# A change to a kernel

A Trainium2 kernel in raw Bass. Each change is traced through the code before it is run; then its result is given, and at the end why.

## The inputs

The reference program's inputs, by name, type and shape:

~~~text
dense_ctx: float32 [2048, 16]
ids: int32 [2048, 39]
tbl_0: float32 [125000, 64]
tbl_1: float32 [1000, 64]
tbl_2: float32 [1250, 64]
tbl_3: float32 [1000, 64]
tbl_4: float32 [125000, 64]
tbl_5: float32 [125000, 64]
tbl_6: float32 [1250, 64]
tbl_7: float32 [12500, 64]
tbl_8: float32 [12500, 64]
tbl_9: float32 [12500, 64]
tbl_10: float32 [1000, 64]
tbl_11: float32 [1250, 64]
tbl_12: float32 [1000, 64]
tbl_13: float32 [12500, 64]
tbl_14: float32 [12500, 64]
tbl_15: float32 [1250, 64]
tbl_16: float32 [1000, 64]
tbl_17: float32 [12500, 64]
tbl_18: float32 [1250, 64]
tbl_19: float32 [1000, 64]
tbl_20: float32 [1000, 64]
tbl_21: float32 [1000, 64]
tbl_22: float32 [1250, 64]
tbl_23: float32 [1000, 64]
tbl_24: float32 [1000, 64]
tbl_25: float32 [12500, 64]
tbl_26: float32 [1250, 64]
tbl_27: float32 [1000, 64]
tbl_28: float32 [1000, 64]
tbl_29: float32 [1000, 64]
tbl_30: float32 [1000, 64]
tbl_31: float32 [1000, 64]
tbl_32: float32 [1000, 64]
tbl_33: float32 [1000, 64]
tbl_34: float32 [1250, 64]
tbl_35: float32 [12500, 64]
tbl_36: float32 [1000, 64]
tbl_37: float32 [1000, 64]
tbl_38: float32 [1000, 64]
W_top1: float32 [757, 512]
b_top1: float32 [512]
W_top2: float32 [512, 256]
b_top2: float32 [256]
W_top3: float32 [256, 1]
~~~

## The kernel

This version passes the check below.

~~~python
from contextlib import ExitStack
import concourse.bass as bass
from concourse import mybir
ALU = mybir.AluOpType
ACT = mybir.ActivationFunctionType
AX = mybir.AxisListType
F32 = mybir.dt.float32
BF16 = mybir.dt.bfloat16
F32R = mybir.dt.float32r
I32 = mybir.dt.int32
FIRST = 0
P = 128
BATCH = 2048
CHUNK = 512
CHUNKS = BATCH // CHUNK
TILES = CHUNK // P
DIM = 64
FIELDS = 39
DENSE = 16
VOCAB = [125000, 1000, 1250, 1000, 125000, 125000, 1250, 12500, 12500, 12500, 1000, 1250, 1000, 12500, 12500,
         1250, 1000, 12500, 1250, 1000, 1000, 1000, 1250, 1000, 1000, 12500, 1250, 1000, 1000, 1000, 1000,
         1000, 1000, 1000, 1250, 12500, 1000, 1000, 1000]
SHELVES = 125
SPLIT = 112
W8, W10, WMID = 8, 10, 100
F8 = [f for f in range(FIELDS) if VOCAB[f] == SHELVES * W8]
F10 = [f for f in range(FIELDS) if VOCAB[f] == SHELVES * W10]
EARLY = F8 + F10
LARGE = [f for f in range(FIELDS) if VOCAB[f] > SHELVES * WMID]
MIDDLE = [f for f in range(FIELDS) if VOCAB[f] == SHELVES * WMID]
NMID = 2
LATE = LARGE + MIDDLE
ORDER = EARLY + LATE
NE, NL = len(EARLY), len(LATE)
NFETCH = NL - NMID
NHOT = NE + NMID
LANE = 32
PER_GROUP = P // LANE
GROUPS = NE // PER_GROUP
GROUP_W = [W8 if ORDER[g * PER_GROUP] in F8 else W10 for g in range(GROUPS)]
G8 = GROUP_W.count(W8)
BATCHES = [(0, 3), (3, G8), (G8, GROUPS)]
PARTS = 3
RE, RL = PARTS * NE, PARTS * NL
PIECE = 25
PIECES = WMID // PIECE
STAGES = 4
PAIRS = FIELDS * (FIELDS - 1) // 2
EARLY_PAIRS = NE * (NE - 1) // 2
KCH = 6
KROWS = [P, P, EARLY_PAIRS - 2 * P, P, P, PAIRS - EARLY_PAIRS + DENSE - 2 * P]
H1, H2 = 512, 256
M1, M2 = H1 // P, H2 // P
ROUND = 12582912.0
QR_ROWS = CHUNKS * NHOT
C_PART, C_J8, C_J10, C_INV, C_OFF, C_NEGW = range(6)
O_SUM = 0
O_E1 = O_SUM + GROUPS * RE
O_E2 = O_E1 + KCH * P
O_L1 = O_E2 + 3 * P
O_L2 = O_L1 + P
O_ID = O_L2 + 3 * P
O_SLOT = O_ID + P
NCONST = O_SLOT + WMID
MID_TILES = min(TILES, CHUNK // (NMID * WMID))
MID_STEPS = {1: [0], 2: [0, 2], 4: [0, 2, 4, 6]}[TILES // MID_TILES]
GROUP_STEPS = [7, 9, 11, 13, 15, 17, 19]
SUM_STEPS = GROUP_STEPS[1:] + [21]
ROW_STEPS = {2: 2, 3: 3}
NEXT_ROW_STEPS = {0: 15, 1: 23}
PIECE_STEPS = [12, 15, 18, 20, 22]
ZRING = 3
def build_tower(nc, ids_rows, ids_cols, dense_t, tab8, tab10, late_tables, w1, w2, columns, fconst, bconst, out):
    assert EARLY_PAIRS <= 3 * P and sum(KROWS) == w1.shape[0] and QR_ROWS <= P
    with ExitStack() as ctx:
        def sb(name, shape, dt):
            return ctx.enter_context(nc.sbuf_tensor(name, shape, dt))
        def ps(name):
            return ctx.enter_context(nc.psum_tensor(name, [P, CHUNK], F32))
        def sem(name):
            return ctx.enter_context(nc.semaphore(name))
        shelf_dram = nc.dram_tensor("shelf_scratch", (CHUNKS, NHOT, CHUNK), BF16, kind="Internal").ap()
        slot_dram = nc.dram_tensor("slot_scratch", (CHUNKS, NHOT, CHUNK), BF16, kind="Internal").ap()
        fc = sb("fc", [P, 6], F32)
        bc = sb("bc", [P, NCONST], BF16)
        shelf_h = sb("shelf_h", [QR_ROWS, CHUNK], BF16)
        slot_h = sb("slot_h", [QR_ROWS, CHUNK], BF16)
        idc = sb("idc", [P, CHUNKS * TILES * NL], I32)
        idx = sb("idx", [P, TILES, NL], I32)
        mid_shelf = sb("mid_shelf", [P, CHUNKS * TILES, NMID], F32)
        mid_slot = sb("mid_slot", [P, CHUNKS * TILES * NMID], F32)
        stage = sb("stage", [P, STAGES, PER_GROUP * W10 * DIM], F32)
        tsum = sb("tsum", [P, NE, W10], F32)
        trest = sb("trest", [P, NE, W10], F32)
        tparts = sb("tparts", [P, NE, LANE], BF16)
        msum = sb("msum", [P, NMID, WMID], F32)
        mrest = sb("mrest", [P, NMID, WMID], F32)
        mparts = sb("mparts", [P, NMID, PARTS, WMID], BF16)
        shelf_b = sb("shelf_b", [P, NHOT, CHUNK], BF16)
        slot_b = sb("slot_b", [P, GROUPS, CHUNK], BF16)
        onehot = sb("onehot", [P, NHOT, CHUNK], BF16)
        picked = sb("picked", [P, GROUPS, CHUNK], BF16)
        mid_picked = sb("mid_picked", [P, MID_TILES * NMID, WMID], F32)
        rows = sb("rows", [P, TILES, NL, DIM], F32)
        rsum = sb("rsum", [P, TILES, NL], F32)
        rrest = sb("rrest", [P, 2, TILES, NL], F32)
        rparts = sb("rparts", [P, TILES, PARTS, NL], BF16)
        s_early = sb("s_early", [RE, CHUNK], BF16)
        s_late = sb("s_late", [RL, CHUNK], BF16)
        factor = sb("factor", [P, CHUNK], F32)
        z = sb("z", [P, CHUNK], F32)
        idr = factor[0:QR_ROWS, :].bitcast(I32)
        shelf_f = z[0:QR_ROWS, :]
        z_hi = sb("z_hi", [P, ZRING, CHUNK], F32R)
        z_lo = sb("z_lo", [P, ZRING, CHUNK], F32R)
        dense = sb("dense", [DENSE, CHUNK], F32)
        w1_hi = sb("w1_hi", [P, KCH, H1], F32R)
        w1_lo = sb("w1_lo", [P, KCH, H1], F32R)
        w2_sb = sb("w2_sb", [P, M1, H2], F32)
        cols = sb("cols", [P, 2 * M2 + M1], F32)
        w3_sb, b1_sb, b2_sb = cols[:, 0:M2], cols[:, M2:M2 + M1], cols[:, M2 + M1:]
        hidden = sb("hidden", [P, M1 + M2, CHUNK], F32)
        w1_raw = hidden
        h1, h2 = hidden[:, 0:M1, :], hidden[:, M1:, :]
        y_sb = sb("y_sb", [1, CHUNK], F32)
        look = ps("look")
        early = ps("early")
        pa = ps("pa")
        pb = ps("pb")
        ph = [ps(f"ph{m}") for m in range(M1)]
        FIRST_BANKS = [look, ph[3]]
        SPREAD_BANKS = ph[0:3]
        sum_w = bc[:, O_SUM:O_E1].rearrange("p (g s) -> p g s", g=GROUPS)
        ident = bc[:, O_ID:O_ID + P]
        slots = bc[:, O_SLOT:NCONST]
        ids_in = sem("ids_in")
        consts_in = sem("consts_in")
        bconst_in = sem("bconst_in")
        idc_in = sem("idc_in")
        dense_in = sem("dense_in")
        w1_in = sem("w1_in")
        w2_in = sem("w2_in")
        w1_rounded = sem("w1_rounded")
        w1_split = sem("w1_split")
        stage_in = [sem(f"stage_in{i}") for i in range(STAGES)]
        stage_summed = sem("stage_summed")
        shelf_calc = sem("shelf_calc")
        shelf_spread = sem("shelf_spread")
        shelf_copied = sem("shelf_copied")
        shelf_ready = sem("shelf_ready")
        slot_ready = sem("slot_ready")
        mid_calc = sem("mid_calc")
        scratch_shelf = sem("scratch_shelf")
        scratch_slot = sem("scratch_slot")
        shelf_in = [sem(f"shelf_in{g}") for g in range(GROUPS + 1)]
        slot_in = [sem(f"slot_in{n}") for n in range(PER_GROUP)]
        zeroed = sem("zeroed")
        table_split = sem("table_split")
        tparts_ready = sem("tparts_ready")
        mid_split = sem("mid_split")
        mparts_ready = sem("mparts_ready")
        onehot_ready = sem("onehot_ready")
        mid_onehot_ready = sem("mid_onehot_ready")
        looked_up = sem("looked_up")
        picked_ready = sem("picked_ready")
        mid_looked_up = sem("mid_looked_up")
        mid_ready = sem("mid_ready")
        idx_ready = sem("idx_ready")
        rows_in = [sem(f"rows_in{t}") for t in range(TILES)]
        rows_summed = [sem(f"rows_summed{t}") for t in range(TILES)]
        row_split = sem("row_split")
        rparts_ready = sem("rparts_ready")
        early_acc = sem("early_acc")
        early_ready = sem("early_ready")
        late_acc = sem("late_acc")
        late_ready = sem("late_ready")
        selected = sem("selected")
        factor_ready = sem("factor_ready")
        z_product = sem("z_product")
        dense_placed = sem("dense_placed")
        z_hi_ready = sem("z_hi_ready")
        z_lo_ready = sem("z_lo_ready")
        h1_acc = sem("h1_acc")
        h1_ready = sem("h1_ready")
        h2_acc = sem("h2_acc")
        h2_ready = sem("h2_ready")
        y_acc = sem("y_acc")
        y_ready = sem("y_ready")
        y_out = sem("y_out")
        block = ctx.enter_context(nc.Block())
        @block.sync
        def _(sp):
            sp.dma_start(idr[:, :], ids_rows).then_inc(ids_in, 16)
            sp.dma_start(fc[:, :], fconst).then_inc(consts_in, 16)
            def to_stage(use, n, src):
                if use >= STAGES:
                    sp.wait_ge(stage_summed, use - STAGES + 1)
                for a, b in ((0, SPLIT), (SPLIT, SHELVES)):
                    sp.dma_start(stage[a:b, use % STAGES, 0:n], src[a:b, :]).then_inc(stage_in[use % STAGES], 16)
            def load_group(g):
                n = PER_GROUP * GROUP_W[g] * DIM
                to_stage(g, n, tab8[:, g * n:(g + 1) * n] if g < G8 else tab10[:, (g - G8) * n:(g - G8 + 1) * n])
            def load_shelves(c, first, last):
                for g in range(first, last):
                    a, b = g * PER_GROUP, min((g + 1) * PER_GROUP, NHOT)
                    sp.dma_start(shelf_b[:, a:b, :],
                                 shelf_dram[bass.ds(c, 1), a:b, :].rearrange("c f n -> c (f n)").partition_broadcast(P)
                                 ).then_inc(shelf_in[g], 16)
            def load_slots(c):
                for lane in range(PER_GROUP):
                    sp.dma_start(slot_b[lane * LANE:(lane + 1) * LANE, :, :],
                                 slot_dram[bass.ds(c, 1), 0:NE, :].rearrange("c (g l) n -> l c g n", l=PER_GROUP)[lane]
                                 .partition_broadcast(LANE)).then_inc(slot_in[lane], 16)
            load_group(0)
            load_group(1)
            sp.wait_ge(slot_ready, 1)
            sp.dma_start(slot_dram.rearrange("c f n -> (c f) n"), slot_h[:, :]).then_inc(scratch_slot, 16)
            load_group(2)
            sp.dma_start(shelf_dram.rearrange("c f n -> (c f) n"), shelf_h[:, :]).then_inc(scratch_shelf, 16)
            sp.wait_ge(scratch_slot, 16)
            load_slots(0)
            for g in range(3, GROUPS):
                load_group(g)
            a = 0
            for k in range(KCH):
                for r0, r1 in ((0, SPLIT), (SPLIT, KROWS[k])):
                    sp.dma_start(w1_raw[r0:r1, k, :], w1[a + r0:a + r1, :]).then_inc(w1_in, 16)
                a += KROWS[k]
            sp.dma_start(w2_sb[:, :, :], w2.rearrange("(k p) n -> p k n", p=P)).then_inc(w2_in, 16)
            sp.wait_ge(scratch_shelf, 16)
            sp.wait_ge(onehot_ready, GROUPS)
            load_shelves(1, 0, 3)
            sp.wait_ge(picked_ready, GROUPS)
            load_slots(1)
            sp.wait_ge(rows_in[TILES - 1], 16 * NL)
            load_shelves(1, 3, GROUPS + 1)
            for i in range(NMID):
                for q in range(PIECES):
                    src = late_tables[NFETCH + i].rearrange("(q r) d -> q (r d)", q=SHELVES)
                    to_stage(GROUPS + i * PIECES + q, PIECE * DIM, src[:, q * PIECE * DIM:(q + 1) * PIECE * DIM])
            with sp.Fori(2, CHUNKS) as c:
                sp.wait_ge(onehot_ready, c * GROUPS)
                load_shelves(c, 0, GROUPS)
                sp.wait_ge(mid_onehot_ready, c - 1)
                load_shelves(c, GROUPS, GROUPS + 1)
                sp.wait_ge(picked_ready, c * GROUPS)
                load_slots(c)
        @block.gpsimd
        def _(pool):
            pool.dma_start(idc[:, :], ids_cols).then_inc(idc_in, 16)
            pool.wait_ge(idc_in, 16)
            def fetch(c, t, fields):
                pool.tensor_copy(idx[:, t, 0:fields], idc[:, bass.ds((c * TILES + t) * NL, fields)]
                                 ).then_inc(idx_ready, 1)
                pool.wait_ge(idx_ready, c * TILES + t + 1)
                pool.nop(nofuse=True)
                for k in range(fields):
                    pool.indirect_dma_start(rows[:, t, k, :], None, late_tables[k],
                                            bass.IndirectOffsetOnAxis(ap=idx[:, t, k:k + 1], axis=0)
                                            ).then_inc(rows_in[t], 16)
            for t in range(TILES):
                fetch(0, t, NL)
            with pool.Fori(1, CHUNKS) as c:
                for t in range(TILES):
                    pool.wait_ge(rows_summed[t], c)
                    fetch(c, t, NFETCH)
        def rows_landed(c, first):
            return 16 * NL if first else 16 * NL + 16 * NFETCH * c
        @block.vector
        def _(dve):
            dve.wait_ge(ids_in, 16)
            dve.wait_ge(consts_in, 16)
            dve.tensor_scalar(shelf_f[:, :], idr[:, :], fc[0:QR_ROWS, C_INV:C_INV + 1],
                              fc[0:QR_ROWS, C_OFF:C_OFF + 1], ALU.mult, ALU.add).then_inc(shelf_calc, 1)
            dve.wait_ge(shelf_calc, 1)
            dve.tensor_scalar(shelf_h[:, :], shelf_f[:, :], ROUND, ROUND, ALU.add,
                              ALU.subtract).then_inc(shelf_ready, 1)
            dve.wait_ge(shelf_ready, 1)
            dve.scalar_tensor_tensor(out=slot_h[:, :], in0=shelf_h[:, :], scalar=fc[0:QR_ROWS, C_NEGW:C_NEGW + 1],
                                     in1=idr[:, :], op0=ALU.mult, op1=ALU.add).then_inc(slot_ready, 1)
            dve.memset(tparts[:, :, :], 0.0).then_inc(zeroed, 1)
            dve.wait_ge(idc_in, 16)
            mid_ids = idc[:, :].rearrange("p (t k) -> p t k", k=NL)[:, :, NFETCH:NL]
            dve.tensor_scalar(mid_shelf[:, :, :], mid_ids, 1.0 / WMID, 0.5 / WMID - 0.5, ALU.mult,
                              ALU.add).then_inc(mid_calc, 1)
            dve.wait_ge(mid_calc, 1)
            dve.tensor_scalar(mid_shelf[:, :, :], mid_shelf[:, :, :], ROUND, ROUND, ALU.add,
                              ALU.subtract).then_inc(mid_calc, 1)
            dve.wait_ge(mid_calc, 2)
            dve.scalar_tensor_tensor(out=mid_slot[:, :].rearrange("p (t k) -> p t k", k=NMID),
                                     in0=mid_shelf[:, :, :], scalar=-float(WMID), in1=mid_ids, op0=ALU.mult,
                                     op1=ALU.add).then_inc(mid_calc, 1)
            def split(value, rest, part, calc, base, done):
                dve.tensor_copy(part(0), value).then_inc(calc, 1)
                dve.wait_ge(calc, base + 1)
                dve.tensor_tensor(rest(0), value, part(0), ALU.subtract).then_inc(calc, 1)
                dve.wait_ge(calc, base + 2)
                dve.tensor_copy(part(1), rest(0)).then_inc(calc, 1)
                dve.wait_ge(calc, base + 3)
                dve.tensor_tensor(rest(1), rest(0), part(1), ALU.subtract).then_inc(calc, 1)
                dve.wait_ge(calc, base + 4)
                dve.tensor_copy(part(2), rest(1)).then_inc(done, 1)
            def sum_stage(use, n, o):
                dve.wait_ge(stage_in[use % STAGES], 32 * (use // STAGES + 1))
                dve.tensor_reduce(o, stage[0:SHELVES, use % STAGES, 0:n * DIM].rearrange("p (r d) -> p r d", d=DIM),
                                  AX.X, ALU.add).then_inc(stage_summed, 1)
            def onehots(c, g):
                a, b = g * PER_GROUP, min((g + 1) * PER_GROUP, NHOT)
                if c is FIRST:
                    dve.wait_ge(shelf_copied, b)
                else:
                    dve.wait_ge(shelf_in[g], 16 * c)
                dve.tensor_scalar(onehot[0:SHELVES, a:b, :], shelf_b[0:SHELVES, a:b, :],
                                  fc[0:SHELVES, C_PART:C_PART + 1], None, ALU.is_equal
                                  ).then_inc(onehot_ready if g < GROUPS else mid_onehot_ready, 1)
            def pick(c, g, bank):
                if g == 0:
                    for lane in range(PER_GROUP):
                        dve.wait_ge(slot_in[lane], 16 * (c + 1))
                dve.wait_ge(looked_up, c * GROUPS + g + 1)
                j = C_J8 if GROUP_W[g] == W8 else C_J10
                dve.scalar_tensor_tensor(out=picked[:, g, :], in0=slot_b[:, g, :], scalar=fc[:, j:j + 1],
                                         in1=bank[:, :], op0=ALU.is_equal, op1=ALU.mult).then_inc(picked_ready, 1)
            def pick_middle(c, r):
                dve.wait_ge(mid_looked_up, (c - 1) * (TILES // MID_TILES) + r + 1)
                if r == 0:
                    dve.wait_ge(mid_calc, 3)
                else:
                    dve.wait_ge(mid_ready, ((c - 1) * TILES + r * MID_TILES) * NMID)
                for n in range(MID_TILES):
                    t = r * MID_TILES + n
                    for i in range(NMID):
                        at = n * NMID + i
                        dve.scalar_tensor_tensor(out=mid_picked[:, at, :], in0=slots,
                                                 scalar=mid_slot[:, bass.ds((c * TILES + t) * NMID + i, 1)],
                                                 in1=look[:, at * WMID:(at + 1) * WMID], op0=ALU.is_equal,
                                                 op1=ALU.mult, accum_out=rsum[:, t, NFETCH + i:NFETCH + i + 1]
                                                 ).then_inc(mid_ready, 1)
            def sum_rows(c, t, first):
                n = NL if first else NFETCH
                dve.wait_ge(rows_in[t], rows_landed(c, first))
                dve.tensor_reduce(rsum[:, t, 0:n], rows[:, t, 0:n, :], AX.X, ALU.add).then_inc(rows_summed[t], 1)
            def split_rows(c, first):
                for t in range(TILES):
                    dve.wait_ge(rows_summed[t], c + 1)
                if not first:
                    dve.wait_ge(mid_ready, c * TILES * NMID)
                split(rsum[:, :, :], lambda i: rrest[:, i, :, :], lambda i: rparts[:, :, i, :], row_split, 4 * c,
                      rparts_ready)
            def multiply(c, k):
                if not (k == 0 and c is FIRST):
                    dve.wait_ge(z_lo_ready, c * KCH + k)
                dve.wait_ge(factor_ready, c * KCH + k + 1)
                dve.tensor_tensor(z[0:KROWS[k], :], factor[0:KROWS[k], :], pb[0:KROWS[k], :],
                                  ALU.mult).then_inc(z_product, 1)
            def remainder(c, k):
                dve.wait_ge(z_hi_ready, c * KCH + k + 1)
                dve.tensor_tensor(z_lo[0:KROWS[k], k % ZRING, :], z[0:KROWS[k], :],
                                  z_hi[0:KROWS[k], k % ZRING, :].bitcast(F32), ALU.subtract).then_inc(z_lo_ready, 1)
            for n, (a, b) in enumerate(BATCHES):
                w = GROUP_W[a]
                for g in range(a, b):
                    sum_stage(g, PER_GROUP * w, tsum[0:SHELVES, g * PER_GROUP:(g + 1) * PER_GROUP, 0:w])
                    if n == 0:
                        onehots(FIRST, g)
                    if g == a and n == 1:
                        for later in range(b - 2, GROUPS):
                            onehots(FIRST, later)
                    if g == a and n > 0:
                        for done in range(*BATCHES[n - 1]):
                            pick(0, done, FIRST_BANKS[done % 2])
                dve.wait_ge(stage_summed, b)
                if n == 0:
                    dve.wait_ge(zeroed, 1)
                fa, fb = a * PER_GROUP, b * PER_GROUP
                split(tsum[0:SHELVES, fa:fb, 0:w], lambda i: (trest, tsum)[i][0:SHELVES, fa:fb, 0:w],
                      lambda i: tparts[0:SHELVES, fa:fb, i * w:(i + 1) * w], table_split, 4 * n, tparts_ready)
            for g in range(*BATCHES[-1]):
                pick(0, g, FIRST_BANKS[g % 2])
            def split_w1(k):
                dve.wait_ge(w1_rounded, k + 1)
                dve.tensor_tensor(w1_lo[0:KROWS[k], k, :], w1_raw[0:KROWS[k], k, :],
                                  w1_hi[0:KROWS[k], k, :].bitcast(F32), ALU.subtract).then_inc(w1_split, 1)
            split_w1(0)
            sum_rows(0, 0, True)
            multiply(FIRST, 0)
            split_w1(1)
            remainder(0, 0)
            sum_rows(0, 1, True)
            multiply(0, 1)
            split_w1(2)
            remainder(0, 1)
            def sum_middle(n):
                i, q = divmod(n, PIECES)
                sum_stage(GROUPS + n, PIECE, msum[0:SHELVES, i, q * PIECE:(q + 1) * PIECE])
                if q == PIECES - 1:
                    dve.wait_ge(stage_summed, GROUPS + n + 1)
                    split(msum[0:SHELVES, i, :], lambda n: (mrest, msum)[n][0:SHELVES, i, :],
                          lambda n: mparts[0:SHELVES, i, n, :], mid_split, 4 * i, mparts_ready)
            def step(c, first=False, last=False):
                if not first:
                    for g in range(0, 0 if last else 3):
                        onehots(c + 1, g)
                    multiply(c, 0)
                    for g in range(3, 3 if last else 4):
                        onehots(c + 1, g)
                    remainder(c, 0)
                    for g in range(4, 4 if last else 6):
                        onehots(c + 1, g)
                    multiply(c, 1)
                    for g in range(6, 6 if last else 7):
                        onehots(c + 1, g)
                    remainder(c, 1)
                for k in range(KCH):
                    if first and k >= 1 and k + 2 < KCH:
                        split_w1(k + 2)
                    for m in range(M1):
                        at = k * M1 + m
                        if not last:
                            if at == 4 and first:
                                onehots(c + 1, 0)
                            if at in GROUP_STEPS:
                                g = GROUP_STEPS.index(at)
                                if g + 1 < GROUPS and first:
                                    onehots(c + 1, g + 1)
                                pick(c + 1, g, look)
                            if at == 18:
                                onehots(c + 1, GROUPS)
                        if m == {1: 1}.get(k, 1) and 0 < k < KCH - 1:
                            remainder(c, k + 1)
                        for t in ROW_STEPS:
                            if at == ROW_STEPS[t]:
                                sum_rows(c, t, first)
                        for t in NEXT_ROW_STEPS:
                            if at == NEXT_ROW_STEPS[t] and not last:
                                sum_rows(c + 1, t, False)
                        if at in MID_STEPS and not first:
                            pick_middle(c, MID_STEPS.index(at))
                        if at == 3:
                            split_rows(c, first)
                        if first and at in PIECE_STEPS:
                            sum_middle(PIECE_STEPS.index(at))
                    if k < 4:
                        multiply(c, k + 2)
                for n in range(len(PIECE_STEPS), NMID * PIECES if first else 0):
                    sum_middle(n)
            step(0, first=True)
            with dve.Fori(1, CHUNKS - 1) as c:
                step(c)
            step(CHUNKS - 1, last=True)
        @block.scalar
        def _(act):
            act.dma_start(bc[:, :], bconst).then_inc(bconst_in, 16)
            act.dma_start(dense[:, :], dense_t[:, 0:CHUNK]).then_inc(dense_in, 16)
            act.dma_start(cols[:, :], columns).then_inc(w2_in, 16)
            for f in range(NE):
                act.wait_ge(shelf_spread, f + 1)
                act.copy(shelf_b[:, f, :], SPREAD_BANKS[f % 3][:, :]).then_inc(shelf_copied, 1)
            act.wait_ge(w1_in, 16 * 2 * KCH)
            for k in range(KCH):
                act.copy(w1_hi[0:KROWS[k], k, :], w1_raw[0:KROWS[k], k, :]).then_inc(w1_rounded, 1)
            def round_z(c, k, last=False):
                act.wait_ge(selected, c * KCH + k + 1)
                act.copy(factor[0:KROWS[k], :], pa[0:KROWS[k], :]).then_inc(factor_ready, 1)
                act.wait_ge(z_product, c * KCH + k + 1)
                if k == KCH - 1:
                    act.wait_ge(dense_in, 16 * (c + 1))
                    act.copy(z[0:DENSE, :], dense[:, :]).then_inc(dense_placed, 1)
                    act.wait_ge(dense_placed, c + 1)
                    if not last:
                        act.dma_start(dense[:, :], dense_t[:, bass.ds((c + 1) * CHUNK, CHUNK)]).then_inc(dense_in, 16)
                act.copy(z_hi[0:KROWS[k], k % ZRING, :], z[0:KROWS[k], :]).then_inc(z_hi_ready, 1)
            act.wait_ge(early_acc, 1)
            act.copy(s_early[:, :], early[0:RE, :]).then_inc(early_ready, 1)
            act.wait_ge(w2_in, 32)
            round_z(0, 0)
            round_z(0, 1)
            def step(c, first=False, last=False):
                for k in range(KCH):
                    if k == 1:
                        act.wait_ge(late_acc, c + 1)
                        act.copy(s_late[:, :], look[0:RL, :]).then_inc(late_ready, 1)
                    if k < 4:
                        round_z(c, k + 2, last)
                for m in range(M1):
                    if m == M2 and not last:
                        act.wait_ge(early_acc, c + 2)
                        act.copy(s_early[:, :], early[0:RE, :]).then_inc(early_ready, 1)
                    act.wait_ge(h1_acc, c * M1 + m + 1)
                    act.activation(h1[:, m, :], ph[m][:, :], ACT.Relu, bias=b1_sb[:, m:m + 1]).then_inc(h1_ready, 1)
                if not last:
                    round_z(c + 1, 0)
                    round_z(c + 1, 1)
                for m in range(M2):
                    act.wait_ge(h2_acc, c * M2 + m + 1)
                    act.activation(h2[:, m, :], ph[m][:, :], ACT.Relu, bias=b2_sb[:, m:m + 1]).then_inc(h2_ready, 1)
                act.wait_ge(y_acc, c + 1)
                if not first:
                    act.wait_ge(y_out, 16 * c)
                act.copy(y_sb[:, :], ph[2][0:1, :]).then_inc(y_ready, 1)
                act.wait_ge(y_ready, c + 1)
                act.dma_start(out[:, bass.ds(c * CHUNK, CHUNK)], y_sb[:, :]).then_inc(y_out, 16)
            step(0, first=True)
            with act.Fori(1, CHUNKS - 1) as c:
                step(c)
            step(CHUNKS - 1, last=True)
            act.wait_ge(y_out, 16 * CHUNKS)
        @block.tensor
        def _(pe):
            pe.wait_ge(bconst_in, 16)
            def lookup(c, g, bank):
                pe.wait_ge(onehot_ready, c * GROUPS + g + 1)
                for lane in range(PER_GROUP):
                    f = g * PER_GROUP + lane
                    mm = pe.matmul(bank[lane * LANE:(lane + 1) * LANE, :], tparts[0:SHELVES, f, :],
                                   onehot[0:SHELVES, f, :], start=True, stop=True)
                mm.then_inc(looked_up, 1)
            def sum_lanes(c, g):
                pe.wait_ge(picked_ready, c * GROUPS + g + 1)
                mm = pe.matmul(early[0:RE, :], sum_w[:, g, :], picked[:, g, :], start=(g == 0),
                               stop=(g == GROUPS - 1))
                if g == GROUPS - 1:
                    mm.then_inc(early_acc, 1)
            def lookup_middle(c, r):
                if r == 0:
                    pe.wait_ge(mid_onehot_ready, c)
                    pe.wait_ge(mparts_ready, NMID)
                else:
                    pe.wait_ge(mid_ready, ((c - 1) * TILES + r * MID_TILES) * NMID)
                for n in range(MID_TILES):
                    t = r * MID_TILES + n
                    for i in range(NMID):
                        a = (n * NMID + i) * WMID
                        for part in range(PARTS):
                            mm = pe.matmul(look[:, a:a + WMID], onehot[0:SHELVES, NE + i, t * P:(t + 1) * P],
                                           mparts[0:SHELVES, i, part, :], start=(part == 0), stop=(part == PARTS - 1))
                mm.then_inc(mid_looked_up, 1)
            def transpose_late(c, first):
                pe.wait_ge(rparts_ready, c + 1)
                if not first:
                    pe.wait_ge(mid_ready, c * TILES * NMID)
                for t in range(TILES):
                    mm = pe.matmul(look[0:RL, t * P:(t + 1) * P], rparts[:, t, :, :].rearrange("p a f -> p (a f)"),
                                   ident, start=True, stop=True)
                mm.then_inc(late_acc, 1)
            def select(c, k):
                n = KROWS[k]
                def pick_rows(bank, o_early=None, o_late=None):
                    if o_early is not None:
                        mm = pe.matmul(bank[0:n, :], bc[0:RE, o_early:o_early + n], s_early[:, :],
                                       start=True, stop=o_late is None)
                    if o_late is not None:
                        mm = pe.matmul(bank[0:n, :], bc[0:RL, o_late:o_late + n], s_late[:, :],
                                       start=o_early is None, stop=True)
                    return mm
                if k == 0:
                    pe.wait_ge(early_ready, c + 1)
                if k == 3:
                    pe.wait_ge(late_ready, c + 1)
                if not (k == 0 and c is FIRST):
                    pe.wait_ge(z_product, c * KCH + k)
                pick_rows(pa, O_E1 + k * P, O_L1 if k == 5 else None)
                if k < 3:
                    pick_rows(pb, O_E2 + k * P).then_inc(selected, 1)
                else:
                    pick_rows(pb, None, O_L2 + (k - 3) * P).then_inc(selected, 1)
            pe.wait_ge(shelf_ready, 1)
            for f in range(NE):
                if f >= 3:
                    pe.wait_ge(shelf_copied, f - 2)
                pe.matmul(SPREAD_BANKS[f % 3][:, :], ident[0:QR_ROWS, f:f + 1].to_broadcast([QR_ROWS, P]),
                          shelf_h[:, :], start=True, stop=True).then_inc(shelf_spread, 1)
            for a, b in BATCHES:
                for g in range(a, b):
                    pe.wait_ge(tparts_ready, BATCHES.index((a, b)) + 1)
                    if g >= 2:
                        pe.wait_ge(picked_ready, g - 1)
                    lookup(0, g, FIRST_BANKS[g % 2])
                    if g > 0:
                        sum_lanes(0, g - 1)
            sum_lanes(0, GROUPS - 1)
            select(FIRST, 0)
            select(0, 1)
            pe.wait_ge(w2_in, 32)
            def step(c, first=False, last=False):
                for k in range(KCH):
                    pe.wait_ge(z_hi_ready, c * KCH + k + 1)
                    if first:
                        pe.wait_ge(w1_split, k + 1)
                    n = KROWS[k]
                    for m in range(M1):
                        if k == 0 and m == 2 and not first:
                            pe.wait_ge(y_ready, c)
                        hi, lo = w1_hi[0:n, k, m * P:(m + 1) * P], w1_lo[0:n, k, m * P:(m + 1) * P]
                        pe.matmul(ph[m][:, :], hi, z_hi[0:n, k % ZRING, :], start=(k == 0), stop=False)
                        pe.matmul(ph[m][:, :], lo, z_hi[0:n, k % ZRING, :], start=False, stop=False)
                        if m == 0:
                            pe.wait_ge(z_lo_ready, c * KCH + k + 1)
                        mm = pe.matmul(ph[m][:, :], hi, z_lo[0:n, k % ZRING, :], start=False, stop=(k == KCH - 1))
                        if k == KCH - 1:
                            mm.then_inc(h1_acc, 1)
                        at = k * M1 + m
                        if not last and at in GROUP_STEPS:
                            g = GROUP_STEPS.index(at)
                            if g > 0:
                                pe.wait_ge(picked_ready, (c + 1) * GROUPS + g)
                            else:
                                pe.wait_ge(late_ready, c + 1)
                            lookup(c + 1, g, look)
                        if not last and at in SUM_STEPS:
                            sum_lanes(c + 1, SUM_STEPS.index(at))
                        if not first and at in MID_STEPS:
                            lookup_middle(c, MID_STEPS.index(at))
                        if at == 5:
                            transpose_late(c, first)
                    if k < 4:
                        select(c, k + 2)
                if not last:
                    select(c + 1, 0)
                for k in range(M1):
                    pe.wait_ge(h1_ready, c * M1 + max(k + 1, M2))
                    for m in range(M2):
                        mm = pe.matmul(ph[m][:, :], w2_sb[:, k, m * P:(m + 1) * P], h1[:, k, :],
                                       start=(k == 0), stop=(k == M1 - 1))
                        if k == M1 - 1:
                            mm.then_inc(h2_acc, 1)
                    if k == 1 and not last:
                        select(c + 1, 1)
                for m in range(M2):
                    pe.wait_ge(h2_ready, c * M2 + m + 1)
                    mm = pe.matmul(ph[2][0:1, :], w3_sb[:, m:m + 1], h2[:, m, :], start=(m == 0),
                                   stop=(m == M2 - 1))
                mm.then_inc(y_acc, 1)
            step(0, first=True)
            with pe.Fori(1, CHUNKS - 1) as c:
                step(c)
            step(CHUNKS - 1, last=True)
def _pairs():
    early = [(a, b) for a in range(NE) for b in range(a + 1, NE)]
    late = [(a, b) for a in range(NE) for b in range(NE, FIELDS)]
    late += [(a, b) for a in range(NE, FIELDS) for b in range(a + 1, FIELDS)]
    late[2 * P:2 * P] = [None] * DENSE
    return [early[0:P], early[P:2 * P], early[2 * P:], late[0:P], late[P:2 * P], late[2 * P:]]
def _w1_rows(np):
    index = {pair: n for n, pair in enumerate(zip(*(x.tolist() for x in np.triu_indices(FIELDS, k=1))))}
    rows, dense = [], PAIRS
    for chunk in _pairs():
        for pair in chunk:
            if pair is None:
                rows.append(dense)
                dense += 1
            else:
                rows.append(index[tuple(sorted((ORDER[pair[0]], ORDER[pair[1]])))])
    return np.array(rows)
def _shape_constants(np):
    fconst = np.zeros((P, 6), np.float32)
    p = np.arange(P)
    fconst[:, C_PART] = p
    for col, w in ((C_J8, W8), (C_J10, W10)):
        r = p % LANE
        fconst[:, col] = np.where(r < PARTS * w, r % w, -1)
    for row in range(QR_ROWS):
        f = row % NHOT
        w = VOCAB[ORDER[f]] // SHELVES if f < NE else WMID
        fconst[row, C_INV] = 1.0 / w
        fconst[row, C_OFF] = 0.5 / w - 0.5
        fconst[row, C_NEGW] = -w
    bconst = np.zeros((P, NCONST), np.float32)
    for g in range(GROUPS):
        w = GROUP_W[g]
        for lane in range(PER_GROUP):
            for i in range(PARTS):
                a = lane * LANE + i * w
                bconst[a:a + w, O_SUM + g * RE + i * NE + g * PER_GROUP + lane] = 1
    for k, chunk in enumerate(_pairs()):
        for r, pair in enumerate(chunk):
            for place, o_early, o_late in zip(pair or (), (O_E1 + k * P, O_E2 + k * P), (O_L1, O_L2 + (k - 3) * P)):
                for i in range(PARTS):
                    if place < NE:
                        bconst[i * NE + place, o_early + r] = 1
                    else:
                        bconst[i * NL + place - NE, o_late + r] = 1
    bconst[p, O_ID + p] = 1
    bconst[:, O_SLOT:] = np.arange(WMID)
    return fconst, bconst
def kernel(**inputs):
    import numpy as np
    import concourse.bacc as bacc
    from concourse.bass_utils import run_bass_kernel_spmd
    nc = bacc.Bacc("TRN2", target_bir_lowering=False, num_devices=1)
    arrays = {}
    def dram(name, a):
        a = np.ascontiguousarray(a)
        arrays[name] = a
        return nc.dram_tensor(name, a.shape, mybir.dt.from_np(a.dtype), kind="ExternalInput").ap()
    ids = np.asarray(inputs["ids"])
    hot = np.array(EARLY + LATE[NFETCH:])
    by_field = ids.T[hot].reshape(NHOT, CHUNKS, CHUNK).transpose(1, 0, 2).reshape(QR_ROWS, CHUNK)
    by_row = ids[:, np.array(LATE)].reshape(BATCH // P, P, NL).transpose(1, 0, 2).reshape(P, -1)
    def shelves(fields):
        return np.concatenate([np.asarray(inputs[f"tbl_{f}"]).reshape(SHELVES, -1) for f in fields], axis=1)
    columns = np.concatenate([np.asarray(inputs[n]).reshape(-1, P).T for n in ("W_top3", "b_top1", "b_top2")], axis=1)
    fconst, bconst = _shape_constants(np)
    out = nc.dram_tensor("out", (1, BATCH), F32, kind="ExternalOutput").ap()
    build_tower(
        nc, dram("ids_rows", by_field), dram("ids_cols", by_row), dram("dense_t", np.asarray(inputs["dense_ctx"]).T),
        dram("tab8", shelves(F8)), dram("tab10", shelves(F10)), [dram(f"tab_{f}", inputs[f"tbl_{f}"]) for f in LATE],
        dram("w1", np.asarray(inputs["W_top1"])[_w1_rows(np)]), dram("w2", inputs["W_top2"]),
        dram("columns", columns), dram("fconst", fconst), dram("bconst", bconst.astype(np.dtype("bfloat16"))), out)
    r = run_bass_kernel_spmd(nc, [arrays], core_ids=[0])
    return r.results[0]["out"].reshape(BATCH, 1)
~~~

## The check

Each version is built for the chip and then run in the instruction-level simulator with its race detector on. The run must end, and the outputs must be finite and agree with the reference within bounds. A version can fail by a data race, a semaphore race, a deadlock, NaN or inf, wrong values, a read of memory that it has not written, or a refusal by the build. The simulator fills memory that was never written with NaN and refuses most reads of bytes that still belong to an earlier tile. The race detector takes semaphore waits and drains, with what follows from them, as order. Queue order serves between TensorE's matmuls and transposes, except in the row-tile case below; on another engine it does not order a compute instruction's write after an earlier compute instruction's read, whatever the distance. It also counts as data races, when nothing orders them, two engines on one PSUM bank and 32-partition quadrant, reads included; two matmuls from different row tiles of one tiling mode into one bank and quadrant; and two Pool instructions in which different Q7 cores both read or both write the same 16 partitions, the cores being counted from each operand's start partition. A wait on an engine's compute instruction covers its earlier compute instructions. Most reads of SBUF or PSUM bytes last written under another tensor's name are refused, padding included.

## Change 1, to the kernel above

~~~diff
--- before.py
+++ after.py
@@ -68,6 +68,7 @@
 SUM_STEPS = GROUP_STEPS[1:] + [21]
 ROW_STEPS = {2: 2, 3: 3}
 NEXT_ROW_STEPS = {0: 15, 1: 23}
+HOT_STEPS = {3: 10, 4: 12, 5: 14, 6: 16}
 PIECE_STEPS = [12, 15, 18, 20, 22]
 ZRING = 3
 def build_tower(nc, ids_rows, ids_cols, dense_t, tab8, tab10, late_tables, w1, w2, columns, fconst, bconst, out):
@@ -216,6 +217,7 @@
             sp.wait_ge(slot_ready, 1)
             sp.dma_start(slot_dram.rearrange("c f n -> (c f) n"), slot_h[:, :]).then_inc(scratch_slot, 16)
             load_group(2)
+            sp.dma_start(bc[:, 0:O_ID], bconst[:, 0:O_ID]).then_inc(bconst_in, 16)
             sp.dma_start(shelf_dram.rearrange("c f n -> (c f) n"), shelf_h[:, :]).then_inc(scratch_shelf, 16)
             sp.wait_ge(scratch_slot, 16)
             load_slots(0)
@@ -357,25 +359,38 @@
                 dve.wait_ge(z_hi_ready, c * KCH + k + 1)
                 dve.tensor_tensor(z_lo[0:KROWS[k], k % ZRING, :], z[0:KROWS[k], :],
                                   z_hi[0:KROWS[k], k % ZRING, :].bitcast(F32), ALU.subtract).then_inc(z_lo_ready, 1)
-            for n, (a, b) in enumerate(BATCHES):
+            def sum_group(g):
+                w = GROUP_W[g]
+                sum_stage(g, PER_GROUP * w, tsum[0:SHELVES, g * PER_GROUP:(g + 1) * PER_GROUP, 0:w])
+            def split_groups(n):
+                a, b = BATCHES[n]
                 w = GROUP_W[a]
-                for g in range(a, b):
-                    sum_stage(g, PER_GROUP * w, tsum[0:SHELVES, g * PER_GROUP:(g + 1) * PER_GROUP, 0:w])
-                    if n == 0:
-                        onehots(FIRST, g)
-                    if g == a and n == 1:
-                        for later in range(b - 2, GROUPS):
-                            onehots(FIRST, later)
-                    if g == a and n > 0:
-                        for done in range(*BATCHES[n - 1]):
-                            pick(0, done, FIRST_BANKS[done % 2])
                 dve.wait_ge(stage_summed, b)
                 if n == 0:
                     dve.wait_ge(zeroed, 1)
                 fa, fb = a * PER_GROUP, b * PER_GROUP
                 split(tsum[0:SHELVES, fa:fb, 0:w], lambda i: (trest, tsum)[i][0:SHELVES, fa:fb, 0:w],
                       lambda i: tparts[0:SHELVES, fa:fb, i * w:(i + 1) * w], table_split, 4 * n, tparts_ready)
-            for g in range(*BATCHES[-1]):
+            for g in (0, 1, 2):
+                sum_group(g)
+                onehots(FIRST, g)
+            split_groups(0)
+            for g in (3, 4):
+                onehots(FIRST, g)
+            for g in (0, 1):
+                pick(0, g, FIRST_BANKS[g % 2])
+            sum_group(3)
+            pick(0, 2, FIRST_BANKS[0])
+            onehots(FIRST, 5)
+            sum_group(4)
+            split_groups(1)
+            onehots(FIRST, 6)
+            sum_group(5)
+            for g in (3, 4):
+                pick(0, g, FIRST_BANKS[g % 2])
+            sum_group(6)
+            split_groups(2)
+            for g in (5, 6):
                 pick(0, g, FIRST_BANKS[g % 2])
             def split_w1(k):
                 dve.wait_ge(w1_rounded, k + 1)
@@ -399,18 +414,16 @@
                           lambda n: mparts[0:SHELVES, i, n, :], mid_split, 4 * i, mparts_ready)
             def step(c, first=False, last=False):
                 if not first:
-                    for g in range(0, 0 if last else 3):
-                        onehots(c + 1, g)
                     multiply(c, 0)
-                    for g in range(3, 3 if last else 4):
-                        onehots(c + 1, g)
+                    if not last:
+                        onehots(c + 1, 0)
                     remainder(c, 0)
-                    for g in range(4, 4 if last else 6):
-                        onehots(c + 1, g)
                     multiply(c, 1)
-                    for g in range(6, 6 if last else 7):
-                        onehots(c + 1, g)
+                    if not last:
+                        onehots(c + 1, 1)
                     remainder(c, 1)
+                    if not last:
+                        onehots(c + 1, 2)
                 for k in range(KCH):
                     if first and k >= 1 and k + 2 < KCH:
                         split_w1(k + 2)
@@ -424,7 +437,10 @@
                                 if g + 1 < GROUPS and first:
                                     onehots(c + 1, g + 1)
                                 pick(c + 1, g, look)
-                            if at == 18:
+                            for g in HOT_STEPS:
+                                if at == HOT_STEPS[g] and not first:
+                                    onehots(c + 1, g)
+                            if at == 22:
                                 onehots(c + 1, GROUPS)
                         if m == {1: 1}.get(k, 1) and 0 < k < KCH - 1:
                             remainder(c, k + 1)
@@ -442,15 +458,15 @@
                             sum_middle(PIECE_STEPS.index(at))
                     if k < 4:
                         multiply(c, k + 2)
-                for n in range(len(PIECE_STEPS), NMID * PIECES if first else 0):
-                    sum_middle(n)
             step(0, first=True)
+            for n in range(len(PIECE_STEPS), NMID * PIECES):
+                sum_middle(n)
             with dve.Fori(1, CHUNKS - 1) as c:
                 step(c)
             step(CHUNKS - 1, last=True)
         @block.scalar
         def _(act):
-            act.dma_start(bc[:, :], bconst).then_inc(bconst_in, 16)
+            act.dma_start(bc[:, O_ID:], bconst[:, O_ID:]).then_inc(bconst_in, 16)
             act.dma_start(dense[:, :], dense_t[:, 0:CHUNK]).then_inc(dense_in, 16)
             act.dma_start(cols[:, :], columns).then_inc(w2_in, 16)
             for f in range(NE):
@@ -570,6 +586,7 @@
                     pe.wait_ge(shelf_copied, f - 2)
                 pe.matmul(SPREAD_BANKS[f % 3][:, :], ident[0:QR_ROWS, f:f + 1].to_broadcast([QR_ROWS, P]),
                           shelf_h[:, :], start=True, stop=True).then_inc(shelf_spread, 1)
+            pe.wait_ge(bconst_in, 32)
             for a, b in BATCHES:
                 for g in range(a, b):
                     pe.wait_ge(tparts_ready, BATCHES.index((a, b)) + 1)
~~~

### Trace

1. The diff, hunk by hunk.
 - A constant `HOT_STEPS = {3: 10, 4: 12, 5: 14, 6: 16}` is added.
 - SP: a new DMA writes `bc[:, 0:O_ID]` and adds 16 to `bconst_in`. It is issued after `load_group(2)`.
 - DVE prologue: the loop over `BATCHES` is unrolled by hand into `sum_group`, `split_groups`, `onehots` and `pick` calls. It touches `stage`, `tsum`, `trest`, `tparts`, `shelf_b`, `onehot`, `slot_b`, `picked`, `fc`, and banks `look` and `ph[3]`.
 - DVE step preamble: `onehots(c + 1, 0..2)` are spread between multiplies and remainders. Groups 3 to 6 move into the loop.
 - DVE loop: groups 3 to 6 run at steps 10, 12, 14, 16, and the middle onehot moves from 18 to 22.
 - DVE: the remaining `sum_middle` calls move from inside `step(0)` to just after it.
 - ACT: its constant DMA now covers only `bc[:, O_ID:]`, still adding 16 to `bconst_in`.
 - PE: `pe.wait_ge(bconst_in, 32)` comes after the spread matmuls.

2. Sizes. VOCAB holds 20 fields of 1000 and 8 of 1250, so NE=28, GROUPS=7 and G8=5. There are 3 large and 8 middle fields, so NL=11, NFETCH=9, NHOT=30 and QR_ROWS=120. BATCHES is (0,3), (3,5), (5,7). MID_TILES=min(4, 512//200)=2, so MID_STEPS=[0,2].

3. The split of `bc`. The column ranges 0:O_ID and O_ID:NCONST are disjoint and together cover the tensor, so the two writes do not overlap and nothing stays unwritten. Both are plain copies in one dtype from SP and ACT, which is legal for HWDGE.

4. Who waits on `bconst_in`? PE opens with `pe.wait_ge(bconst_in, 16)`, kept unchanged. Next come `pe.wait_ge(shelf_ready, 1)` and the spread matmuls, which read `ident[0:QR_ROWS, f:f + 1]`, columns that ACT's DMA writes. The new wait for 32 stands after all 28 of them.

5. Can the wait for 16 be met by something other than ACT's DMA? SP's new DMA adds 16 to the same semaphore. Before it SP passes `sp.wait_ge(slot_ready, 1)`, which DVE raises after `ids_in`, `consts_in` and three computations. None of these depends on ACT's DMA or on PE's wait. `load_group(0)` to `load_group(2)` have use < 4 and wait for nothing. So SP's DMA may be in flight while ACT's is unfinished, and before PE has passed its wait.

6. Values. ACT's DMA reaches 16 by per-engine increments, and so does SP's. With ACT at 9 and SP at 7 the semaphore reads 16, and PE goes on with part of `ident` missing. SP's DMA alone can also supply all 16. The Trainium skill's DMA page describes exactly this: two DMAs in flight sharing one semaphore let a wait pass on the other's early completions, and only the full count of a DMA means that its data landed.

7. Does another line close it? `shelf_ready` comes from DVE and covers `ids_in` and `consts_in` only. ACT's own stream waits on nothing before its DMA, and SP never waits for it. In likely timing ACT's DMA lands first, since it is issued at the start, but likely timing is no order. Even then SP's increment is not ordered with PE's wait for 16. Compare `w2_in`, also shared by SP and ACT: both of its waits ask for 32, the whole total. The first wait on `bconst_in` does not, so the fault stands.

8. Is the wait for 32 sound? The total is exactly 32, so both DMAs are complete. `sum_w`, all `select` weights and the later `ident` reads come after it. DVE reads `slots` in `pick_middle` after `mid_looked_up`, which PE raises after this wait. That part closes.

9. Prologue: stage counts and deadlock. `split_groups(1)` waits for `stage_summed` 5, and `sum_group(3)` and `sum_group(4)` precede it. `split_groups(2)` waits for 7, after groups 5 and 6. SP's load of group 4 needs `stage_summed` 1, that of 5 needs 2, and that of 6 needs 3; all are reached early.
 - Onehots FIRST run in order 0..6, so the `onehot_ready` values match `lookup`. Groups 3 and 4 wait for `shelf_copied` 16 and 20, which ACT reaches with PE's spread alone.
 - `pick(0, 0)` needs `slot_in` at 16; SP issues those loads before group 3, so `sum_group(3)` after the picks does not block them.
 - `lookup(0, 2)` needs `picked_ready` 1, then `pick(0, 2)` needs `looked_up` 3. `lookup(0, 3)` needs `tparts_ready` 2 and `picked_ready` 2; `lookup(0, 5)` needs 3 and 4, and picks 3 and 4 precede `split_groups(2)`. The cycle test comes out empty.

10. Prologue banks. Groups alternate between `look` and `ph[3]`. Lookup g waits for `picked_ready` g-1, so pick g-2 has finished with the bank. `pick(0, 2, FIRST_BANKS[0])` matches 2 % 2 = 0, and both other loops use g % 2.

11. Steady loop, c=1. Onehots 0, 1, 2 come before step 0; 3 at step 10, 4 at 12, 5 at 14, 6 at 16. PE looks them up at 7, 9, 11, 13, 15, 17, 19, each after its onehot in DVE's order. Ascending order keeps `onehot_ready` at (c+1)*7+g+1. DVE overwrites group g after `pick(c, g)` in the earlier step had waited for its lookup. For c=3, `last` skips them all, HOT_STEPS included, since that loop sits under `if not last`.

12. Shelf loads. SP at c=2 waits for `onehot_ready` 14, which step 0 produces by at=17, where `onehots(1, 6)` runs. For c=3 it waits for 21, reached at step 16 of c=1. Each `shelf_in[g]` increment follows the onehot that consumed the previous one.

13. Middle onehot at 22. It overwrites `onehot[28:30]` after `pick_middle` r=1 at step 2 waited for its lookups. In step 0 it waits for `shelf_in[7]` 16, issued before the piece loads, and the piece at 22 follows it. SP's `mid_onehot_ready` c-1 is 1 at c=2, so that holds.

14. Moved `sum_middle`. Pieces 5 to 7 still run after step 0's loop and before `Fori`, the same place in DVE's stream. `lookup_middle(1, 0)` still waits for `mparts_ready` 2.

15. Weighing. The rearranged DVE work closes everywhere. The certain fault is the shared `bconst_in`: PE's first wait for 16 can be met by increments of either DMA, and SP's increment is ordered with that wait by nothing. It is met at the start of the kernel. The unordered `ident` read is its consequence, a data race behind the semaphore race. The forecast is that the race detector reports a semaphore race on `bconst_in`.

Verdict before the run: it fails with a semaphore race (chance of passing: 5 in 100).

### Result

The version failed with a semaphore race.

~~~text
SemaphoreRace: SP (I-62) increments semaphore 102:bconst_in from 16 to 32 and is not ordered after PE (I-1301)'s wait for it >= 16, which can be met by Activation (I-1030) (incremented it to 16) and also by this update: on hardware the wait may pass after either.
~~~

## Trying a fix

Steps 6, 7 and 15 found this fault: SP (I-62), the `bc[:, 0:O_ID]` DMA, raises `bconst_in` from 16 to 32 unordered with PE (I-1301)'s opening wait for 16, meant for Activation (I-1030). SP's DMA needs its own semaphore, leaving that early wait in place.

~~~diff
--- before.py
+++ after.py
@@ -138,4 +138,5 @@
         consts_in = sem("consts_in")
         bconst_in = sem("bconst_in")
+        select_in = sem("select_in")
         idc_in = sem("idc_in")
         dense_in = sem("dense_in")
@@ -218,5 +219,5 @@
             sp.dma_start(slot_dram.rearrange("c f n -> (c f) n"), slot_h[:, :]).then_inc(scratch_slot, 16)
             load_group(2)
-            sp.dma_start(bc[:, 0:O_ID], bconst[:, 0:O_ID]).then_inc(bconst_in, 16)
+            sp.dma_start(bc[:, 0:O_ID], bconst[:, 0:O_ID]).then_inc(select_in, 16)
             sp.dma_start(shelf_dram.rearrange("c f n -> (c f) n"), shelf_h[:, :]).then_inc(scratch_shelf, 16)
             sp.wait_ge(scratch_slot, 16)
@@ -587,5 +588,5 @@
                 pe.matmul(SPREAD_BANKS[f % 3][:, :], ident[0:QR_ROWS, f:f + 1].to_broadcast([QR_ROWS, P]),
                           shelf_h[:, :], start=True, stop=True).then_inc(shelf_spread, 1)
-            pe.wait_ge(bconst_in, 32)
+            pe.wait_ge(select_in, 16)
             for a, b in BATCHES:
                 for g in range(a, b):
~~~

Each semaphore now has one DMA, so 16 on `bconst_in` covers `ident` and `slots`, and 16 on `select_in` covers `sum_w` and the selection weights. PE keeps both waits, and SP's DMA depends on neither. One more semaphore stays below the 256 on the core, of which some are reserved. A second fault hidden in the rearranged DVE work is the remaining risk; the shelf, lookup and stage counts recount without a cycle, so passing is likely. Chance of passing: 92 in 100.

The patched version passed the check.

The pass confirms that a semaphore per DMA removes the race on `bconst_in`, and that the rearranged DVE work, which the patch leaves as it was, brings no second fault in this check; the patched version was not run on a chip. The patch cures the fault: both DMAs may still be in flight together and the early wait for 16 stays, so it adds no order between the two DMAs and gives up no part of the change.

## Why change 1 failed

The rule that decides the case: an increment that a wait for at least a count did not count, but that can help to meet it in place of the counted ones, is safe only when it is ordered after that wait or after the increments that the wait counted. SP's was ordered after neither. Before the change one DMA loaded all of `bc`, so the wait had a single source.

A chip could be harmed. The Trainium skill's page on DMA bandwidth and descriptors says that a semaphore shared by two DMAs in flight can fill from a mixture of their engines' increments. PE could then read `ident` for the spread matmuls before ACT's columns had landed (not run).

The trace in hindsight. The forecast was right, and for the true cause. Steps 4 to 7 decided it, and they hold: two producers of 16, a first wait for 16, and no line ordering SP's DMA after that wait. Step 7's comparison with `w2_in` holds too, since both of its waits ask for 32.

The result confirms the race on `bconst_in`. It does not show the mixed count of 9 and 7 in step 6, nor a stale `ident` read; neither was observed. The patched version left the rearranged work of steps 9 to 14 untouched and passed, which agrees with the conclusions of those steps taken together; no run tested one of their hunks alone. Step 10 miscounts: besides `pick(0, 2, FIRST_BANKS[0])` the prologue has three loops of picks, over (0, 1), (3, 4) and (5, 6), not two. All three use `g % 2`, so its conclusion stands.

To carry over. When one load is split into two DMAs that share a semaphore, check every wait below the new total: it holds only if the DMA that it does not count is ordered after that wait, or after the increments that the wait counts; otherwise either DMA's increments can meet it.
